# A change to a kernel

A Trainium2 kernel in Tile for eight cores. Each change is traced through the code before it is run; then its result is given, and at the end why.

## The inputs

From the reference program:

~~~python
kernel_name = 'mk_adj_resnorm_d2_adj_r2_97ec63'
~~~

The reference program's inputs, by name, type and shape, before any split over the cores:

~~~text
x: bfloat16 [4096, 512]
adj: bfloat16 [4096, 4096]
L0_gnn_key: bfloat16 [4096, 512]
L0_gnn_value: bfloat16 [4096, 512]
L0_gnn_Wq: bfloat16 [512, 512]
L0_gnn_bq: bfloat16 [512]
L0_gnn_Wk: bfloat16 [512, 512]
L0_gnn_bk: bfloat16 [512]
L0_gnn_Wv: bfloat16 [512, 512]
L0_gnn_bv: bfloat16 [512]
L0_gnn_Wm: bfloat16 [512, 512]
L0_gnn_bm: bfloat16 [512]
L1_gnn_W: bfloat16 [512, 512]
L1_gnn_b: bfloat16 [512]
~~~

## The kernel

This version passes the check below.

~~~python
import concourse.bass as bass
from concourse import mybir
from concourse.masks import make_identity
BF = mybir.dt.bfloat16
I16 = mybir.dt.int16
F32 = mybir.dt.float32
ACT = mybir.ActivationFunctionType
OP = mybir.AluOpType
GROUPS = [list(range(8))]
KB = 1024
BIG = 1.0e9
SCALE = 1.0 / (64.0 * BIG)
THR = 1.0e-5 / BIG
EPS = 1.0e-5
def input_shard_spec():
    rows = (("core_a", "core_b", "hbm"), None)
    return {"x": rows, "adj": rows}
def kernel(tc, ins, outs):
    nc = tc.nc
    out = outs[0]
    x, adj = ins["x"], ins["adj"]
    key, value = ins["L0_gnn_key"], ins["L0_gnn_value"]
    def kview(w):
        return w[:, :].rearrange("(k p) d -> p k d", p=128)
    arena = tc.tile_pool(name="arena", bufs=1)
    with arena as ar:
        def at(shape, dt, off_kb, name):
            return ar.tile(shape, dt, name=name, offset=int(off_kb * KB))
        keyT = at([128, 4, 4096], BF, 0, "keyT")
        val = at([128, 32, 512], BF, 32, "val")
        adjT = at([128, 32, 512], BF, 64, "adjT")
        Wq = at([128, 4, 512], BF, 96, "Wq")
        Wk = at([128, 4, 512], BF, 100, "Wk")
        Msb = at([128, 4, 512], BF, 104, "Msb")
        Wv = at([128, 4, 512], BF, 108, "Wv")
        qT = at([128, 4, 512], BF, 112, "qT")
        xn = at([128, 4, 512], BF, 116, "xn")
        G = at([128, 4, 512], BF, 120, "G")
        WT = at([128, 4, 512], BF, 124, "WT")
        WmT = at([128, 4, 512], BF, 128, "WmT")
        xT = at([128, 4, 512], BF, 132, "xT")
        warm = at([128, 512], BF, 143, "warm")
        zrow = at([128, 512], F32, 136, "zrow")
        brow = at([128, 512], BF, 138, "brow")
        bmrow = at([128, 512], BF, 139, "bmrow")
        ident = at([128, 128], BF, 140, "ident")
        bias16 = at([16, 128], BF, 140.25, "bias16")
        bcol = at([128, 16], BF, 140.5, "bcol")
        wc = at([128, 4], BF, 140.5625, "wc")
        bqw = at([128, 4], F32, 140.59375, "bqw")
        csb = at([128, 4], F32, 140.625, "csb")
        epsb = at([128, 1], F32, 140.65625, "epsb")
        bqB = at([128, 4, 128], BF, 141, "bqB")
        bvB = at([128, 4, 128], BF, 142, "bvB")
        wk_cm = tc.tile_pool(name="wk", bufs=2)
        pu_cm = tc.psum_pool(name="pu", bufs=1)
        ps_cm = tc.psum_pool(name="ps", bufs=2)
        wk = wk_cm.__enter__()
        pu = pu_cm.__enter__()
        ps = ps_cm.__enter__()
        nc.scalar.preload_act_table_set("natural_log_exp_and_others")
        nc.vector.memset(warm[:], 0.0)
        nc.vector.memset(epsb[:], EPS)
        wq, wkk = ins["L0_gnn_Wq"], ins["L0_gnn_Wk"]
        for k in range(4):
            nc.sync.dma_start(Wq[:, k, :], wq[k * 128:(k + 1) * 128, :])
            nc.scalar.dma_start(Wk[:, k, :], wkk[k * 128:(k + 1) * 128, :])
        for j, b in enumerate(("bq", "bk", "bv")):
            nc.gpsimd.dma_start(
                bias16[4 * j:4 * j + 4, :],
                ins["L0_gnn_" + b][:].rearrange("(k p) -> k p", p=128),
            )
        make_identity(nc, ident[:])
        nc.gpsimd.dma_start(bmrow[:], ins["L0_gnn_bm"][:].partition_broadcast(128))
        nc.gpsimd.dma_start(brow[:], ins["L1_gnn_b"][:].partition_broadcast(128))
        nc.sync.dma_start_transpose(xT[:], x[:, :])
        adjn = {}
        def load_adj(i, c):
            a = wk.tile([128, 1024], BF, name="adjn", bufs=5)
            nc.sync.dma_start(a[:], adj[i * 128:(i + 1) * 128, c * 1024:(c + 1) * 1024])
            adjn[i, c] = a
        def load_val(c):
            nc.sync.dma_start(
                val[:, c * 8:(c + 1) * 8, :],
                value[c * 1024:(c + 1) * 1024, :].rearrange("(k p) d -> p k d", p=128),
            )
        def load_adjT(c):
            nc.sync.dma_start_transpose(adjT[:, c * 4:(c + 1) * 4, :], adj[:, c * 512:(c + 1) * 512])
        for c in range(4):
            for h in range(2):
                lo = c * 1024 + h * 512
                nc.sync.dma_start_transpose(keyT[:, :, lo:lo + 512], key[lo:lo + 512, :])
            load_adj(0, c)
            load_adj(1, c)
        wp = pu.tile([128, 512], F32, name="e", tag="e")
        for _ in range(9):
            nc.tensor.matmul(wp[:], warm[:, 0:128], warm[:], start=True, stop=True)
        ms = [ps.tile([128, 2, 512], F32, name="s", tag="s") for _ in range(2)]
        for k in range(4):
            for i in range(4):
                nc.tensor.matmul(ms[i // 2][:, i % 2, :], Wq[:, k, i * 128:(i + 1) * 128], Wk[:, k, :], start=k == 0, stop=k == 3)
        for i in range(4):
            if i % 2:
                nc.vector.tensor_copy(Msb[:, i, :], ms[i // 2][:, i % 2, :])
            else:
                nc.scalar.copy(Msb[:, i, :], ms[i // 2][:, i % 2, :])
        pb = pu.tile([128, 1024], BF, name="tp", tag="tp")
        nc.tensor.transpose(pb[:, 0:12], bias16[0:12, :], ident[0:12, 0:12])
        nc.vector.tensor_copy(bcol[:, 0:12], pb[:, 0:12])
        for k in range(4):
            nc.gpsimd.tensor_copy(bqB[:, k, :], bcol[:, k:k + 1].to_broadcast([128, 128]))
            nc.gpsimd.tensor_copy(bvB[:, k, :], bcol[:, 8 + k:9 + k].to_broadcast([128, 128]))
        sm = pu.tile([128, 512], F32, name="u", tag="u", bufs=2)
        for i in range(4):
            for k in range(4):
                nc.tensor.matmul(sm[:, 4 + i:5 + i], Wk[:, k, i * 128:(i + 1) * 128], bcol[:, k:k + 1], start=k == 0, stop=k == 3)
        nc.vector.tensor_scalar(bqw[:], sm[:, 4:8], SCALE, None, OP.mult)
        qs = [ps.tile([128, 2, 512], F32, name="s", tag="s") for _ in range(2)]
        for i in range(4):
            q = qs[i // 2][:, i % 2, :]
            for k in range(4):
                nc.tensor.matmul(q, Msb[:, k, i * 128:(i + 1) * 128], xT[:, k, :], start=k == 0, stop=k == 3)
            if i % 2:
                nc.vector.tensor_scalar(qT[:, i, :], q, SCALE, bqw[:, i:i + 1], OP.mult, OP.add)
            else:
                nc.scalar.activation(qT[:, i, :], q, ACT.Identity, bias=bqw[:, i:i + 1], scale=SCALE)
        for i in range(4):
            for k in range(4):
                nc.tensor.matmul(sm[:, i:i + 1], Wq[:, k, i * 128:(i + 1) * 128], bcol[:, 4 + k:5 + k], start=k == 0, stop=k == 3)
        nc.vector.tensor_copy(wc[:], sm[:, 0:4])
        sc = pu.tile([128, 512], F32, name="u", tag="u", bufs=2)
        for i in range(4):
            for k in range(4):
                nc.tensor.matmul(sc[:, i:i + 1], xT[:, k, i * 128:(i + 1) * 128], wc[:, k:k + 1], start=k == 0, stop=False)
            for k in range(4):
                nc.tensor.matmul(sc[:, i:i + 1], bqB[:, k, :], bcol[:, 4 + k:5 + k], start=False, stop=k == 3)
        nc.vector.tensor_scalar(csb[:], sc[:, 0:4], SCALE, None, OP.mult)
        def prep_G():
            for i in range(4):
                g = pu.tile([128, 512], F32, name="e", tag="e")
                for k in range(4):
                    nc.tensor.matmul(g[:], Wv[:, k, i * 128:(i + 1) * 128], WmT[:, k, :], start=k == 0, stop=k == 3)
                nc.scalar.copy(G[:, i, :], g[:])
            z = pu.tile([128, 512], F32, name="e", tag="e")
            for k in range(4):
                nc.tensor.matmul(z[:], bvB[:, k, :], WmT[:, k, :], start=k == 0, stop=k == 3)
            nc.vector.tensor_add(zrow[:], z[:], bmrow[:])
        us, mxs, PTs, pr = {}, {}, {}, {}
        def start_scores(i):
            us[i] = wk.tile([128, 4096], BF, name="u", bufs=3)
            mxs[i] = wk.tile([128, 4], F32, name="mx", bufs=4)
        def scores(i, c):
            s = ps.tile([128, 1024], F32, name="s", tag="s")
            for h in range(2):
                for k in range(4):
                    lo = c * 1024 + h * 512
                    nc.tensor.matmul(
                        s[:, h * 512:(h + 1) * 512], qT[:, k, i * 128:(i + 1) * 128],
                        keyT[:, k, lo:lo + 512], start=k == 0, stop=k == 3)
            t = wk.tile([128, 1024], BF, name="t")
            if c == 0:
                nc.vector.scalar_tensor_tensor(t[:], s[:], csb[:, i:i + 1], adjn[i, c][:], OP.add, OP.mult)
            else:
                sb = wk.tile([128, 1024], BF, name="sb")
                nc.scalar.activation(sb[:], s[:], ACT.Identity, bias=csb[:, i:i + 1])
                nc.gpsimd.tensor_tensor(t[:], sb[:], adjn[i, c][:], OP.mult)
            hm = wk.tile([128, 1024], BF, name="hm")
            nc.vector.tensor_scalar(hm[:].bitcast(I16), t[:].bitcast(I16), 0x7FFF, None, OP.bitwise_and)
            nc.vector.tensor_scalar(hm[:], hm[:], THR, None, OP.is_lt)
            nc.vector.tensor_tensor_reduce(
                us[i][:, c * 1024:(c + 1) * 1024], t[:], hm[:], scale=BIG, scalar=-3.0e38,
                op0=OP.subtract, op1=OP.max, accum_out=mxs[i][:, c:c + 1])
        def softmax(i):
            u = us[i]
            nm = wk.tile([128, 1], F32, name="nm")
            mb = wk.tile([128, 1], BF, name="mb")
            nc.vector.tensor_reduce(mb[:], mxs[i][:], mybir.AxisListType.X, OP.max)
            nc.vector.tensor_scalar(nm[:], mb[:], -1.0, None, OP.mult)
            rs = wk.tile([128, 2], F32, name="rs")
            for c in range(2):
                sl = slice(c * 2048, (c + 1) * 2048)
                nc.scalar.activation(u[:, sl], u[:, sl], ACT.Exp, bias=nm[:], accum_out=rs[:, c:c + 1])
            r1 = wk.tile([128, 1], F32, name="r1")
            nc.vector.tensor_reduce(r1[:], rs[:], mybir.AxisListType.X, OP.add)
            ri = wk.tile([128, 1], F32, name="ri", bufs=4)
            nc.vector.reciprocal(ri[:], r1[:])
            pr[i] = ri
        def transpose_P(i):
            PT = wk.tile([128, 32, 128], BF, name="PT", bufs=2)
            for c in range(2):
                nc.sync.dma_start_transpose(PT[:, c * 16:(c + 1) * 16, :], us[i][:, c * 2048:(c + 1) * 2048])
            PTs[i] = PT
        def attend(i):
            acc = pu.tile([128, 512], F32, name="u", tag="u", bufs=2)
            for m in range(32):
                nc.tensor.matmul(acc[:], PTs[i][:, m, :], val[:, m, :], start=m == 0, stop=m == 31)
            return acc
        def layernorm(h, o):
            st = wk.tile([128, 6], F32, name="st")
            nc.vector.bn_stats(st[:], h)
            ag = wk.tile([128, 2], F32, name="ag")
            nc.vector.bn_aggr(ag[:], st[:])
            rl = wk.tile([128, 1], F32, name="rl")
            nc.scalar.activation(rl[:], ag[:, 1:2], ACT.Ln, bias=epsb[:])
            nc.scalar.activation(rl[:], rl[:], ACT.Exp, scale=-0.5)
            nc.vector.tensor_scalar(o, h, ag[:, 0:1], rl[:], OP.subtract, OP.mult)
        def transpose4(src):
            tp = pu.tile([128, 4, 128], BF, name="tp", tag="tp")
            for k in range(4):
                nc.tensor.transpose(tp[:, k, :], src[:, k * 128:(k + 1) * 128], ident[:])
            o = O4[n4[0] % 2]
            n4[0] += 1
            nc.vector.tensor_copy(o[:], tp[:])
            return o
        def epilogue(i, acc):
            un = UN
            nc.scalar.activation(un[:], acc[:], ACT.Copy, scale=pr[i][:])
            uT = transpose4(un)
            at_ = pu.tile([128, 512], F32, name="e", tag="e")
            for k in range(4):
                nc.tensor.matmul(at_[:], uT[:, k, :], G[:, k, :], start=k == 0, stop=k == 3)
            xz = XZ[i % 2]
            nc.gpsimd.tensor_tensor(xz[:], xn[:, i, :], zrow[:], OP.add)
            h1 = H1
            nc.vector.tensor_add(h1[:], at_[:], xz[:])
            layernorm(h1[:], xn[:, i, :])
            x1T = transpose4(xn[:, i, :])
            yp = pu.tile([128, 512], F32, name="e", tag="e")
            for k in range(4):
                nc.tensor.matmul(yp[:], x1T[:, k, :], WT[:, k, :], start=k == 0, stop=k == 3)
            y = YO[i % 2]
            nc.scalar.copy(y[:], yp[:])
            return y
        start_scores(0)
        start_scores(1)
        for c in range(4):
            scores(0, c)
            scores(1, c)
        softmax(0)
        softmax(1)
        for c in range(4):
            load_adj(2, c)
        nc.sync.dma_start_transpose(WmT[:], ins["L0_gnn_Wm"][:, :])
        nc.sync.dma_start(Wv[:], kview(ins["L0_gnn_Wv"]))
        load_val(0)
        load_val(1)
        start_scores(2)
        for c in range(4):
            scores(2, c)
        prep_G()
        for c in range(4):
            load_adj(3, c)
        softmax(2)
        transpose_P(0)
        load_val(2)
        load_val(3)
        transpose_P(1)
        start_scores(3)
        for c in range(4):
            scores(3, c)
        softmax(3)
        nc.sync.dma_start(xn[:], kview(x))
        nc.sync.dma_start_transpose(WT[:], ins["L1_gnn_W"][:, :])
        XZ = [at([128, 512], F32, 128 + 2 * j, f"XZ{j}") for j in range(2)]
        H1 = at([128, 512], F32, 132, "H1")
        UN = at([128, 512], BF, 134, "UN")
        YO = [at([128, 512], BF, 135, "YO0"), at([128, 512], BF, 142, "YO1")]
        O4 = [at([128, 4, 128], BF, 141, "O4a"), at([128, 4, 128], BF, 143, "O4b")]
        n4 = [0]
        acc = attend(0)
        transpose_P(2)
        for c in range(4):
            load_adjT(c)
        y0 = epilogue(0, acc)
        acc = attend(1)
        transpose_P(3)
        for c in range(4, 8):
            load_adjT(c)
        ps_cm.__exit__(None, None, None)
        pa_cm = tc.psum_pool(name="pa", bufs=1, reuse_waits="tile")
        pa = pa_cm.__enter__()
        Y = [at([128, 8, 512], BF, (96, 104, 0, 8)[i], f"Y{i}") for i in range(4)]
        ys = [y0, None, None, None]
        with tc.collective(replica_groups=GROUPS, shared_outs=[t[:] for t in Y], sems=4) as cc:
            for i in range(4):
                if i == 1:
                    ys[i] = epilogue(i, acc)
                elif i > 1:
                    acc = attend(i)
                    ys[i] = epilogue(i, acc)
                inc = cc.remote_dma_broadcast_einops(Y[i][:], ys[i][:], remote_sem=cc.sems[i], repeat="R p f -> S p R f")
                cc.wait_inc(cc.sems[i], inc, acquire=[Y[i][:]])
        accs = [pa.tile([128, 512], F32, name=f"acc{i}") for i in range(4)]
        def agg(i, j):
            for r in range(8):
                nc.tensor.matmul(accs[i][:], adjT[:, r * 4 + j, i * 128:(i + 1) * 128], Y[j][:, r, :],
                                 start=j == 0 and r == 0, stop=j == 3 and r == 7)
        def finish(i):
            z = XZ[i % 2]
            nc.vector.tensor_add(z[:], accs[i][:], brow[:])
            h = H1
            nc.vector.scalar_tensor_tensor(h[:], z[:], 0.0, xn[:, i, :], OP.max, OP.add)
            o = YO[i % 2]
            layernorm(h[:], o[:])
            return o
        O = [at([128, 8, 512], BF, (16, 24, 32, 40)[i], f"O{i}") for i in range(4)]
        ov = out[:, :].rearrange("(r j p) d -> j p r d", r=8, j=4, p=128)
        for i in (0, 1):
            for j in (0, 1, 2):
                agg(i, j)
        with tc.collective(replica_groups=GROUPS, shared_outs=[t[:] for t in O], sems=4) as cc:
            for i in range(4):
                for j in range(4):
                    if i > 1 or j == 3:
                        agg(i, j)
                o = finish(i)
                inc = cc.remote_dma_broadcast_einops(O[i][:], o[:], remote_sem=cc.sems[i], repeat="R p f -> S p R f")
                cc.wait_inc(cc.sems[i], inc, acquire=[O[i][:]])
                nc.sync.dma_start(ov[i], O[i][:])
        pa_cm.__exit__(None, None, None)
        pu_cm.__exit__(None, None, None)
        wk_cm.__exit__(None, None, None)
~~~

## The check

Each version is built for the chip and then run in the instruction-level simulator with its race detector on. The run must end, and the outputs must be finite and agree with the reference within bounds. A version can fail by a data race, a semaphore race, a deadlock, NaN or inf, wrong values, a read of memory that it has not written, or a refusal by the build. The simulator fills memory that was never written with NaN and refuses most reads of bytes that still belong to an earlier tile. Tile gives a tile its slot at its first write; tiles of one tag take their slots in the order in which the code first writes them, while other ready work may be reordered; a deadlock over slots is found when the kernel is built.

## Change 1, to the kernel above

~~~diff
--- before.py
+++ after.py
@@ -1,5 +1,6 @@
 import concourse.bass as bass
 from concourse import mybir
+from concourse.libnrt import PhysicalAddress, get_dma_mask_from_physical, logical_to_physical_core_id
 from concourse.masks import make_identity
 BF = mybir.dt.bfloat16
 I16 = mybir.dt.int16
@@ -8,6 +9,7 @@
 OP = mybir.AluOpType
 GROUPS = [list(range(8))]
 KB = 1024
+PE, POOL = mybir.EngineType.PE, mybir.EngineType.Pool
 BIG = 1.0e9
 SCALE = 1.0 / (64.0 * BIG)
 THR = 1.0e-5 / BIG
@@ -58,6 +60,8 @@
         wk = wk_cm.__enter__()
         pu = pu_cm.__enter__()
         ps = ps_cm.__enter__()
+        order_cm = tc.manual_schedule(engines={PE})
+        order_cm.__enter__()
         nc.scalar.preload_act_table_set("natural_log_exp_and_others")
         nc.vector.memset(warm[:], 0.0)
         nc.vector.memset(epsb[:], EPS)
@@ -71,8 +75,6 @@
                 ins["L0_gnn_" + b][:].rearrange("(k p) -> k p", p=128),
             )
         make_identity(nc, ident[:])
-        nc.gpsimd.dma_start(bmrow[:], ins["L0_gnn_bm"][:].partition_broadcast(128))
-        nc.gpsimd.dma_start(brow[:], ins["L1_gnn_b"][:].partition_broadcast(128))
         nc.sync.dma_start_transpose(xT[:], x[:, :])
         adjn = {}
         def load_adj(i, c):
@@ -93,10 +95,14 @@
             load_adj(0, c)
             load_adj(1, c)
         wp = pu.tile([128, 512], F32, name="e", tag="e")
-        for _ in range(9):
+        for _ in range(5):
             nc.tensor.matmul(wp[:], warm[:, 0:128], warm[:], start=True, stop=True)
         ms = [ps.tile([128, 2, 512], F32, name="s", tag="s") for _ in range(2)]
+        pb = pu.tile([128, 1024], BF, name="tp", tag="tp")
         for k in range(4):
+            if k == 3:
+                nc.tensor.transpose(pb[:, 0:12], bias16[0:12, :], ident[0:12, 0:12])
+                nc.vector.tensor_copy(bcol[:, 0:12], pb[:, 0:12])
             for i in range(4):
                 nc.tensor.matmul(ms[i // 2][:, i % 2, :], Wq[:, k, i * 128:(i + 1) * 128], Wk[:, k, :], start=k == 0, stop=k == 3)
         for i in range(4):
@@ -104,30 +110,28 @@
                 nc.vector.tensor_copy(Msb[:, i, :], ms[i // 2][:, i % 2, :])
             else:
                 nc.scalar.copy(Msb[:, i, :], ms[i // 2][:, i % 2, :])
-        pb = pu.tile([128, 1024], BF, name="tp", tag="tp")
-        nc.tensor.transpose(pb[:, 0:12], bias16[0:12, :], ident[0:12, 0:12])
-        nc.vector.tensor_copy(bcol[:, 0:12], pb[:, 0:12])
+        sm = pu.tile([128, 512], F32, name="u", tag="u", bufs=2)
+        for i in range(4):
+            for k in range(4):
+                nc.tensor.matmul(sm[:, 4 + i:5 + i], Wk[:, k, i * 128:(i + 1) * 128], bcol[:, k:k + 1], start=k == 0, stop=k == 3)
+        nc.vector.tensor_scalar(bqw[:], sm[:, 4:8], SCALE, None, OP.mult)
+        for i in range(4):
+            for k in range(4):
+                nc.tensor.matmul(sm[:, i:i + 1], Wq[:, k, i * 128:(i + 1) * 128], bcol[:, 4 + k:5 + k], start=k == 0, stop=k == 3)
+        nc.vector.tensor_copy(wc[:], sm[:, 0:4])
         for k in range(4):
             nc.gpsimd.tensor_copy(bqB[:, k, :], bcol[:, k:k + 1].to_broadcast([128, 128]))
             nc.gpsimd.tensor_copy(bvB[:, k, :], bcol[:, 8 + k:9 + k].to_broadcast([128, 128]))
-        sm = pu.tile([128, 512], F32, name="u", tag="u", bufs=2)
-        for i in range(4):
-            for k in range(4):
-                nc.tensor.matmul(sm[:, 4 + i:5 + i], Wk[:, k, i * 128:(i + 1) * 128], bcol[:, k:k + 1], start=k == 0, stop=k == 3)
-        nc.vector.tensor_scalar(bqw[:], sm[:, 4:8], SCALE, None, OP.mult)
         qs = [ps.tile([128, 2, 512], F32, name="s", tag="s") for _ in range(2)]
+        for k in range(4):
+            for i in range(4):
+                nc.tensor.matmul(qs[i // 2][:, i % 2, :], Msb[:, k, i * 128:(i + 1) * 128], xT[:, k, :], start=k == 0, stop=k == 3)
         for i in range(4):
             q = qs[i // 2][:, i % 2, :]
-            for k in range(4):
-                nc.tensor.matmul(q, Msb[:, k, i * 128:(i + 1) * 128], xT[:, k, :], start=k == 0, stop=k == 3)
             if i % 2:
                 nc.vector.tensor_scalar(qT[:, i, :], q, SCALE, bqw[:, i:i + 1], OP.mult, OP.add)
             else:
                 nc.scalar.activation(qT[:, i, :], q, ACT.Identity, bias=bqw[:, i:i + 1], scale=SCALE)
-        for i in range(4):
-            for k in range(4):
-                nc.tensor.matmul(sm[:, i:i + 1], Wq[:, k, i * 128:(i + 1) * 128], bcol[:, 4 + k:5 + k], start=k == 0, stop=k == 3)
-        nc.vector.tensor_copy(wc[:], sm[:, 0:4])
         sc = pu.tile([128, 512], F32, name="u", tag="u", bufs=2)
         for i in range(4):
             for k in range(4):
@@ -136,16 +140,17 @@
                 nc.tensor.matmul(sc[:, i:i + 1], bqB[:, k, :], bcol[:, 4 + k:5 + k], start=False, stop=k == 3)
         nc.vector.tensor_scalar(csb[:], sc[:, 0:4], SCALE, None, OP.mult)
         def prep_G():
-            for i in range(4):
-                g = pu.tile([128, 512], F32, name="e", tag="e")
+            for i in range(5):
+                tag = ("e", "u", "u", "e", "u")[i]
+                g = pu.tile([128, 512], F32, name=tag, tag=tag, bufs=2 if tag == "u" else 1)
                 for k in range(4):
-                    nc.tensor.matmul(g[:], Wv[:, k, i * 128:(i + 1) * 128], WmT[:, k, :], start=k == 0, stop=k == 3)
-                nc.scalar.copy(G[:, i, :], g[:])
-            z = pu.tile([128, 512], F32, name="e", tag="e")
-            for k in range(4):
-                nc.tensor.matmul(z[:], bvB[:, k, :], WmT[:, k, :], start=k == 0, stop=k == 3)
-            nc.vector.tensor_add(zrow[:], z[:], bmrow[:])
-        us, mxs, PTs, pr = {}, {}, {}, {}
+                    lhsT = Wv[:, k, i * 128:(i + 1) * 128] if i < 4 else bvB[:, k, :]
+                    nc.tensor.matmul(g[:], lhsT, WmT[:, k, :], start=k == 0, stop=k == 3)
+                if i < 4:
+                    nc.scalar.copy(G[:, i, :], g[:])
+                else:
+                    nc.vector.tensor_add(zrow[:], g[:], bmrow[:])
+        us, mxs, PTs, pr, nms, rss = {}, {}, {}, {}, {}, {}
         def start_scores(i):
             us[i] = wk.tile([128, 4096], BF, name="u", bufs=3)
             mxs[i] = wk.tile([128, 4], F32, name="mx", bufs=4)
@@ -158,7 +163,7 @@
                         s[:, h * 512:(h + 1) * 512], qT[:, k, i * 128:(i + 1) * 128],
                         keyT[:, k, lo:lo + 512], start=k == 0, stop=k == 3)
             t = wk.tile([128, 1024], BF, name="t")
-            if c == 0:
+            if c == i:
                 nc.vector.scalar_tensor_tensor(t[:], s[:], csb[:, i:i + 1], adjn[i, c][:], OP.add, OP.mult)
             else:
                 sb = wk.tile([128, 1024], BF, name="sb")
@@ -170,40 +175,45 @@
             nc.vector.tensor_tensor_reduce(
                 us[i][:, c * 1024:(c + 1) * 1024], t[:], hm[:], scale=BIG, scalar=-3.0e38,
                 op0=OP.subtract, op1=OP.max, accum_out=mxs[i][:, c:c + 1])
-        def softmax(i):
-            u = us[i]
-            nm = wk.tile([128, 1], F32, name="nm")
+        def row_max(i):
+            nms[i] = wk.tile([128, 1], F32, name="nm")
+            rss[i] = wk.tile([128, 4], F32, name="rs")
             mb = wk.tile([128, 1], BF, name="mb")
             nc.vector.tensor_reduce(mb[:], mxs[i][:], mybir.AxisListType.X, OP.max)
-            nc.vector.tensor_scalar(nm[:], mb[:], -1.0, None, OP.mult)
-            rs = wk.tile([128, 2], F32, name="rs")
+            nc.vector.tensor_scalar(nms[i][:], mb[:], -1.0, None, OP.mult)
+        def exps(i, c):
+            sl = slice(c * 1024, (c + 1) * 1024)
+            nc.scalar.activation(us[i][:, sl], us[i][:, sl], ACT.Exp, bias=nms[i][:], accum_out=rss[i][:, c:c + 1])
+        def row_sum(i):
+            r1 = wk.tile([128, 1], F32, name="r1")
+            nc.vector.tensor_reduce(r1[:], rss[i][:], mybir.AxisListType.X, OP.add)
+            pr[i] = wk.tile([128, 1], F32, name="ri", bufs=4)
+            nc.vector.reciprocal(pr[i][:], r1[:])
+        def transpose_P(i):
+            PTs[i] = wk.tile([128, 32, 128], BF, name="PT", bufs=2)
             for c in range(2):
-                sl = slice(c * 2048, (c + 1) * 2048)
-                nc.scalar.activation(u[:, sl], u[:, sl], ACT.Exp, bias=nm[:], accum_out=rs[:, c:c + 1])
-            r1 = wk.tile([128, 1], F32, name="r1")
-            nc.vector.tensor_reduce(r1[:], rs[:], mybir.AxisListType.X, OP.add)
-            ri = wk.tile([128, 1], F32, name="ri", bufs=4)
-            nc.vector.reciprocal(ri[:], r1[:])
-            pr[i] = ri
-        def transpose_P(i):
-            PT = wk.tile([128, 32, 128], BF, name="PT", bufs=2)
-            for c in range(2):
-                nc.sync.dma_start_transpose(PT[:, c * 16:(c + 1) * 16, :], us[i][:, c * 2048:(c + 1) * 2048])
-            PTs[i] = PT
+                nc.sync.dma_start_transpose(PTs[i][:, c * 16:(c + 1) * 16, :], us[i][:, c * 2048:(c + 1) * 2048])
         def attend(i):
             acc = pu.tile([128, 512], F32, name="u", tag="u", bufs=2)
+            accu[i] = acc
             for m in range(32):
                 nc.tensor.matmul(acc[:], PTs[i][:, m, :], val[:, m, :], start=m == 0, stop=m == 31)
-            return acc
-        def layernorm(h, o):
-            st = wk.tile([128, 6], F32, name="st")
-            nc.vector.bn_stats(st[:], h)
+                yield
+        def take(filler, n):
+            for _ in range(n):
+                if next(filler, 0) == 0:
+                    return
+        def norm_scale(st, o, h):
             ag = wk.tile([128, 2], F32, name="ag")
-            nc.vector.bn_aggr(ag[:], st[:])
+            nc.vector.bn_aggr(ag[:], st)
             rl = wk.tile([128, 1], F32, name="rl")
             nc.scalar.activation(rl[:], ag[:, 1:2], ACT.Ln, bias=epsb[:])
             nc.scalar.activation(rl[:], rl[:], ACT.Exp, scale=-0.5)
             nc.vector.tensor_scalar(o, h, ag[:, 0:1], rl[:], OP.subtract, OP.mult)
+        def layernorm(h, o):
+            st = wk.tile([128, 6], F32, name="st")
+            nc.vector.bn_stats(st[:], h)
+            norm_scale(st[:], o, h)
         def transpose4(src):
             tp = pu.tile([128, 4, 128], BF, name="tp", tag="tp")
             for k in range(4):
@@ -212,53 +222,60 @@
             n4[0] += 1
             nc.vector.tensor_copy(o[:], tp[:])
             return o
-        def epilogue(i, acc):
+        def epilogue(i, filler):
             un = UN
-            nc.scalar.activation(un[:], acc[:], ACT.Copy, scale=pr[i][:])
+            nc.scalar.activation(un[:], accu[i][:], ACT.Copy, scale=pr[i][:])
+            take(filler, 4)
             uT = transpose4(un)
+            take(filler, 3)
             at_ = pu.tile([128, 512], F32, name="e", tag="e")
             for k in range(4):
                 nc.tensor.matmul(at_[:], uT[:, k, :], G[:, k, :], start=k == 0, stop=k == 3)
-            xz = XZ[i % 2]
-            nc.gpsimd.tensor_tensor(xz[:], xn[:, i, :], zrow[:], OP.add)
             h1 = H1
-            nc.vector.tensor_add(h1[:], at_[:], xz[:])
+            nc.vector.tensor_add(h1[:], at_[:], XZ[i % 2][:])
             layernorm(h1[:], xn[:, i, :])
+            take(filler, 14)
             x1T = transpose4(xn[:, i, :])
+            take(filler, 3)
             yp = pu.tile([128, 512], F32, name="e", tag="e")
             for k in range(4):
                 nc.tensor.matmul(yp[:], x1T[:, k, :], WT[:, k, :], start=k == 0, stop=k == 3)
-            y = YO[i % 2]
-            nc.scalar.copy(y[:], yp[:])
-            return y
+            nc.scalar.copy(YO[i % 2][:], yp[:])
+        def skip_sum(i):
+            nc.gpsimd.tensor_tensor(XZ[i % 2][:], xn[:, i, :], zrow[:], OP.add)
         start_scores(0)
         start_scores(1)
         for c in range(4):
             scores(0, c)
             scores(1, c)
-        softmax(0)
-        softmax(1)
-        for c in range(4):
-            load_adj(2, c)
+        row_max(0)
+        row_max(1)
+        load_adj(2, 0)
+        load_adj(2, 1)
+        nc.sync.dma_start(Wv[:], kview(ins["L0_gnn_Wv"]))
         nc.sync.dma_start_transpose(WmT[:], ins["L0_gnn_Wm"][:, :])
-        nc.sync.dma_start(Wv[:], kview(ins["L0_gnn_Wv"]))
+        nc.gpsimd.dma_start(bmrow[:], ins["L0_gnn_bm"][:].partition_broadcast(128))
+        nc.gpsimd.dma_start(brow[:], ins["L1_gnn_b"][:].partition_broadcast(128))
+        load_adj(2, 2)
+        load_adj(2, 3)
         load_val(0)
         load_val(1)
         start_scores(2)
         for c in range(4):
             scores(2, c)
-        prep_G()
-        for c in range(4):
-            load_adj(3, c)
-        softmax(2)
+            exps(0, c)
+        row_sum(0)
         transpose_P(0)
         load_val(2)
         load_val(3)
+        prep_G()
+        for c in range(4):
+            exps(1, c)
+        row_sum(1)
+        row_max(2)
+        for c in range(4):
+            load_adj(3, c)
         transpose_P(1)
-        start_scores(3)
-        for c in range(4):
-            scores(3, c)
-        softmax(3)
         nc.sync.dma_start(xn[:], kview(x))
         nc.sync.dma_start_transpose(WT[:], ins["L1_gnn_W"][:, :])
         XZ = [at([128, 512], F32, 128 + 2 * j, f"XZ{j}") for j in range(2)]
@@ -267,56 +284,81 @@
         YO = [at([128, 512], BF, 135, "YO0"), at([128, 512], BF, 142, "YO1")]
         O4 = [at([128, 4, 128], BF, 141, "O4a"), at([128, 4, 128], BF, 143, "O4b")]
         n4 = [0]
-        acc = attend(0)
+        accu = {}
+        f = attend(0)
+        take(f, 32)
+        for c in range(4):
+            exps(2, c)
+        row_sum(2)
+        start_scores(3)
+        for c in range(4):
+            scores(3, c)
+        row_max(3)
         transpose_P(2)
-        for c in range(4):
+        for c in range(2):
             load_adjT(c)
-        y0 = epilogue(0, acc)
-        acc = attend(1)
+        skip_sum(0)
+        for c in range(4):
+            exps(3, c)
+        row_sum(3)
+        f = attend(1)
+        epilogue(0, f)
+        take(f, 32)
+        skip_sum(1)
         transpose_P(3)
-        for c in range(4, 8):
+        for c in range(2, 8):
             load_adjT(c)
         ps_cm.__exit__(None, None, None)
         pa_cm = tc.psum_pool(name="pa", bufs=1, reuse_waits="tile")
         pa = pa_cm.__enter__()
+        accs = [pa.tile([128, 512], F32, name=f"acc{i}") for i in range(4)]
+        def agg(i, j, first, last):
+            for r in range(8):
+                nc.tensor.matmul(accs[i][:], adjT[:, r * 4 + j, i * 128:(i + 1) * 128], Y[j][:, r, :],
+                                 start=first and r == 0, stop=last and r == 7)
+                yield
+        def early_agg():
+            for j in range(2):
+                for i in range(4):
+                    yield from agg(i, j, j == 0, False)
         Y = [at([128, 8, 512], BF, (96, 104, 0, 8)[i], f"Y{i}") for i in range(4)]
-        ys = [y0, None, None, None]
         with tc.collective(replica_groups=GROUPS, shared_outs=[t[:] for t in Y], sems=4) as cc:
             for i in range(4):
-                if i == 1:
-                    ys[i] = epilogue(i, acc)
-                elif i > 1:
-                    acc = attend(i)
-                    ys[i] = epilogue(i, acc)
-                inc = cc.remote_dma_broadcast_einops(Y[i][:], ys[i][:], remote_sem=cc.sems[i], repeat="R p f -> S p R f")
+                inc = cc.remote_dma_broadcast_einops(Y[i][:], YO[i % 2][:], remote_sem=cc.sems[i], repeat="R p f -> S p R f")
                 cc.wait_inc(cc.sems[i], inc, acquire=[Y[i][:]])
-        accs = [pa.tile([128, 512], F32, name=f"acc{i}") for i in range(4)]
-        def agg(i, j):
-            for r in range(8):
-                nc.tensor.matmul(accs[i][:], adjT[:, r * 4 + j, i * 128:(i + 1) * 128], Y[j][:, r, :],
-                                 start=j == 0 and r == 0, stop=j == 3 and r == 7)
+                if i < 3:
+                    f = attend(i + 2) if i < 2 else early_agg()
+                    epilogue(i + 1, f)
+                    if i < 2:
+                        skip_sum(i + 2)
+                    take(f, 64)
         def finish(i):
             z = XZ[i % 2]
             nc.vector.tensor_add(z[:], accs[i][:], brow[:])
             h = H1
             nc.vector.scalar_tensor_tensor(h[:], z[:], 0.0, xn[:, i, :], OP.max, OP.add)
-            o = YO[i % 2]
-            layernorm(h[:], o[:])
-            return o
+            layernorm(h[:], YO[i % 2][:])
         O = [at([128, 8, 512], BF, (16, 24, 32, 40)[i], f"O{i}") for i in range(4)]
         ov = out[:, :].rearrange("(r j p) d -> j p r d", r=8, j=4, p=128)
-        for i in (0, 1):
-            for j in (0, 1, 2):
-                agg(i, j)
         with tc.collective(replica_groups=GROUPS, shared_outs=[t[:] for t in O], sems=4) as cc:
             for i in range(4):
                 for j in range(4):
-                    if i > 1 or j == 3:
-                        agg(i, j)
-                o = finish(i)
-                inc = cc.remote_dma_broadcast_einops(O[i][:], o[:], remote_sem=cc.sems[i], repeat="R p f -> S p R f")
-                cc.wait_inc(cc.sems[i], inc, acquire=[O[i][:]])
+                    if j > 1:
+                        take(agg(i, j, False, j == 3), 9)
+                finish(i)
+                for arm in tc.SwitchCoreId([POOL], n=256):
+                    rank = arm.logical % 8
+                    dst = logical_to_physical_core_id(arm.logical - rank, arm.node_id_4, trn_type="TRN2")
+                    pa0 = PhysicalAddress.from_phys(dst)
+                    masks = [get_dma_mask_from_physical(
+                        logical_to_physical_core_id(arm.logical - rank + r, arm.node_id_4, trn_type="TRN2"), dst)
+                        for r in range(8)]
+                    cc.remote_dma(O[i][:, rank, :], YO[i % 2][:], remote_sem=cc.sems[i],
+                                  pid=pa0.pnc, routing_id=pa0.rid, dma_engine_mask=masks[rank])
+                    if rank == 0:
+                        cc.wait_inc(cc.sems[i], sum(bin(m).count("1") for m in masks), acquire=[O[i][:]])
                 nc.sync.dma_start(ov[i], O[i][:])
+        order_cm.__exit__(None, None, None)
         pa_cm.__exit__(None, None, None)
         pu_cm.__exit__(None, None, None)
         wk_cm.__exit__(None, None, None)
~~~

### Trace

1. The hunks in order.
 - Imports and constants: physical core-id helpers, `PE`, `POOL`.
 - `tc.manual_schedule(engines={PE})` spans the body, closed before the pools.
 - The `bmrow`/`brow` loads move behind the `Wv`/`WmT` loads.
 - Warm-up goes from 9 to 5 matmuls; the `pb` transpose (tag "tp") moves inside the `ms` loop; `wc` moves ahead of `qs`; the `qs` loop becomes k-outer.
 - `prep_G` alternates tags "e" and "u".
 - `scores` uses `c == i` for the Vector path.
 - `softmax` splits into `row_max`, `exps` (four 1024-column pieces), `row_sum`.
 - `attend` becomes a generator; `take` pulls from it; `epilogue` takes a filler; `skip_sum` fills `XZ`.
 - Loads are reordered; `accs` and `agg` move ahead of the first collective, and half the aggregation runs inside it.
 - The second collective replaces the broadcast with `SwitchCoreId` arms and `cc.remote_dma`.

2. Prologue PSUM. With k outer in `qs`, do four open groups share a bank? `qs[i // 2][:, i % 2, :]` is 512 fp32 = 2 KiB, so each i has its own bank. The Trainium skill's PSUM page limits `first_mm` clearing to the bank of the output, so the groups do not clear each other. The `pb` transpose in the middle of `ms` lands in the "tp" bank: harmless. `sm` holds columns 4:8, then 0:4; every group of four matmuls closes before the next starts, and clearing bits leaves the data for the reads. Both pairs of banks fit: pu has e 1 + tp 1 + u 2 = 4, ps 2 × 2 = 4.

3. First writes of moved names. `bcol` is written from `pb` before `sm` and `bqB` read it. `wc` is copied before `sc`. `bmrow` is loaded before `prep_G` reads it in `tensor_add(zrow[:], g[:], bmrow[:])`; `brow` before `finish`. `accu = {}` precedes the first `take`. All are named and filled in order.

4. Slots in a fixed PE order. Tag "u" is first written as sm, sc, g1, g2, g4, acc0, acc1, acc2, acc3 over two slots. g4 needs g1's `scalar.copy`, which needs only g1's matmuls. acc1 starts inside `epilogue(0, f)` and takes g4's slot, freed by the `zrow` add. acc2 takes acc0's slot, freed by the `UN` activation of epilogue 0. acc3 needs acc1's activation, issued in epilogue 1. Tag "e": wp, g0, g3, then at_/yp alternating; at_ of epilogue 0 is consumed by `h1` without later PE work. No PE instruction waits on a later PE instruction.

5. SBUF slots. "nm" has two: `row_max(2)` needs nms[0], read last by `exps(0, 3)`, written earlier in the code. `row_max(3)` needs nms[1], done after `exps(1, 3)`. "rs" is first written by `exps`: 0, 1, 2, 3, with `row_sum(0)` before `exps(2, 0)`. us[3] needs slot 0, released by `transpose_P(0)`. PT2 needs attend(0), all 32 matmuls of which precede it; PT3 needs attend(1), completed by `take(f, 32)`. The adjn tiles are consumed in load order over five slots. These close.

6. Do generators lose matmuls? `take` stops on `next(filler, 0) == 0`; a yield gives None, and None == 0 is false. Epilogue 0 takes 4 + 3 + 14 + 3 = 24 and `take(f, 32)` gets the remaining 8. For `early_agg`, 2 × 4 × 8 = 64 matmuls: 24 in epilogue 3 and 40 in `take(f, 64)`. In the last loop, `take(agg(...), 9)` runs 8 matmuls and the end. Each acc[i] gets j = 0..3 with one start and one stop, in its own bank.

7. Is `XZ` ready and `xn` not yet overwritten? `skip_sum(0)` precedes epilogue 0; `skip_sum(1)` precedes epilogue 1; `skip_sum(2)` and `skip_sum(3)` follow epilogues 1 and 2, after the reads of XZ[0] and XZ[1]. Each reads `xn[:, i, :]` before the layernorm of that i rewrites it. Correct values.

8. First collective. Trip 0 sends YO[0], trip 1 YO[1] from epilogue 1, trip 2 YO[0] from epilogue 2, trip 3 YO[1] from epilogue 3. Y0 and Y1 are acquired by their `wait_inc` before `early_agg` reads them. Can PE in epilogue 3 stand behind an aggregation matmul that waits for peers? It can, but those matmuls need only sends 0 and 1, which precede on every core; no cross-core cycle. Y2 and Y3 are read only after trips 2 and 3.

9. Second collective, the sends. In every arm, `dst` is the physical id of `arm.logical - rank`, so the destination is always rank 0 of the group. Rank 3, for example, writes `O[i][:, 3, :]` on core 0 from its YO. Core 0 receives all eight slices r = 0..7, and `sum(bin(m).count("1") for m in masks)` counts one per engine per sender. Whether `cc.remote_dma` raises the semaphore by exactly the number of mask bits is not in the printed lines. Each of the four trips has its own semaphore, so trips cannot mix.

10. Who writes O on cores 1 to 7? The parent broadcast each slice to all cores: `cc.remote_dma_broadcast_einops(O[i][:], ...)`. The new line has one destination, rank 0, so no instruction on any core writes O[i] of cores 1..7. The wait is likewise only `if rank == 0`. Yet the next line stands outside the arms: `nc.sync.dma_start(ov[i], O[i][:])`. It runs on all eight cores. On core 5, trip 0, it reads 128 × 8 KiB at arena offset 16 KiB, bytes that last held `keyT` columns (0 to 32 KiB); trips 2 and 3 read 32 to 48 KiB, which held `val`.

11. Could something make that read legitimate? `shared_outs=[t[:] for t in O]` hands the tiles to the collective, and `acquire=[O[i][:]]` hands them back only in rank 0's arm. The stores on cores 1..7 follow the arm, but no data arrives there. The reads are therefore of a tile never written on those cores, over bytes an earlier tile filled; the check names both as refused. If the read were let through, `out` on those cores would hold softmax-key or value bits. A pass would require that only core 0's `out` counts and that the simulator does not follow tile ownership through the arms; neither is in the printed lines.

12. Other places in the last hunk. YO[0] is rewritten by `finish(2)` after the trip 0 send reads it; the send is traced before it, and Tile keeps such an order for accesses it records. H1 and XZ reuse in `finish` is on Vector, with recorded dependencies. The PE order closes in the same block it opens.

13. Weighing. PSUM groups, slots, PE order, generators and the first collective all close. The one fault found is certain on every schedule: cores 1..7 store O tiles that nothing writes there. The forecast is a refused read of unwritten or stale tile bytes on a non-zero rank. The main doubt is a deliberate gather to rank 0, whose explicit `if rank == 0` suggests that only that core's output may be inspected.

Verdict before the run: it reads memory that it has not written, or goes out of bounds (chance of passing: 42 in 100).

### Result

The version read memory that it had not written, or went out of bounds.

~~~text
concourse.bass_interp.WorkerFailure: Worker process crashed during simulation: 2 (exit code 1), 4 (exit code 1), 5 (exit code 1), 6 (exit code 1), 7 (exit code 1), 8 (exit code 1)
Worker 2 raised RuntimeError: Attempt to read data for sbuf tensor O0_1070 (id: 148) accessed memory that's potentially conflicting with
- keyT_97 (line 30, id: 6)
(The other workers' errors are in this exception's `raised`, and on stderr.)
~~~

## Trying a fix

Steps 10 and 11 found it: worker 2's refused read is trip 0's store of `O0_1070` (id 148), whose bytes still belong to `keyT_97` (id 6). The single-destination `cc.remote_dma` causes it. Every core stores `O[i]`, so every core must receive all eight slices and wait for them.

~~~diff
--- before.py
+++ after.py
@@ -347,15 +347,6 @@
                         take(agg(i, j, False, j == 3), 9)
                 finish(i)
-                for arm in tc.SwitchCoreId([POOL], n=256):
-                    rank = arm.logical % 8
-                    dst = logical_to_physical_core_id(arm.logical - rank, arm.node_id_4, trn_type="TRN2")
-                    pa0 = PhysicalAddress.from_phys(dst)
-                    masks = [get_dma_mask_from_physical(
-                        logical_to_physical_core_id(arm.logical - rank + r, arm.node_id_4, trn_type="TRN2"), dst)
-                        for r in range(8)]
-                    cc.remote_dma(O[i][:, rank, :], YO[i % 2][:], remote_sem=cc.sems[i],
-                                  pid=pa0.pnc, routing_id=pa0.rid, dma_engine_mask=masks[rank])
-                    if rank == 0:
-                        cc.wait_inc(cc.sems[i], sum(bin(m).count("1") for m in masks), acquire=[O[i][:]])
+                inc = cc.remote_dma_broadcast_einops(O[i][:], YO[i % 2][:], remote_sem=cc.sems[i], repeat="R p f -> S p R f")
+                cc.wait_inc(cc.sems[i], inc, acquire=[O[i][:]])
                 nc.sync.dma_start(ov[i], O[i][:])
         order_cm.__exit__(None, None, None)
~~~

Each core now receives all eight slices of `O[i]`, and its store waits for the returned count through `acquire=[O[i][:]]`. The four semaphores keep the trips apart, and `YO` still alternates. The fixed PE order, the split softmax and the early aggregation stay. The last two have run only as far as this first refused read, so a race or value fault behind it remains the risk. The send form itself already passed in the kernel above. Chance of passing: 87 in 100.

The patched version passed the check.

The pass confirms that the broadcast and its wait on every core cure the refused read; the patched version was not run on a chip. It gives up the change's gather to rank 0, and leaves `POOL` and the core-id helpers unused. It gives up nothing else, but "every core must receive all eight slices" is too strong: the store could instead go into the `rank == 0` arm, if only that core's `out` is compared.

## Why change 1 failed

The deciding rule is the check's own: most reads of bytes that still belong to an earlier tile are refused, and by the message this store's read is one of them. A declared wait brings no data. A reader after the join waits for the largest count that any arm announced, and the join pads the other arms up to it, so the stores on cores that receive nothing could go ahead instead of hanging. By the code that holds for seven cores; the message lists six crashed workers. Before the change the broadcast filled `O` on every core.

By the code, a chip would store `keyT` or `val` bytes into `out` on the seven cores.

The trace in hindsight. The forecast was right, and by the right cause; steps 10 and 11 decided it. One detail of step 1 is loose: the PE order is closed before `pa`, `pu` and `wk`, but `ps` is closed inside its span; nothing turned on it. Step 9 left the count raised by `cc.remote_dma` open, and it stays open, since the patched version no longer uses that send. Step 11's doubt, whether the simulator follows ownership through the arms, is settled by the message: it refused the read. Step 13's doubt, whether only rank 0's output counts, also stays open, because the patched version fills and stores `O` on all eight cores.

To carry over. When a broadcast to all cores becomes a send to one rank, check that every later read of the destination buffer, stores to DRAM included, runs only on cores where something writes that buffer: limit the read to the receiving rank, or fill the buffer on the other cores as well.
